# A change to a kernel

A Trainium2 kernel in raw Bass. Each change is traced through the code before it is run; then its result is given, and at the end why.

## The inputs

From the reference program:

~~~python
kernel_name = 'mk_flamingo_gated_d1_seqx_r8_3669c9'
~~~

The reference program's inputs, by name, type and shape:

~~~text
x: float32 [32, 128, 128]
ctx_1024: float32 [32, 120, 128]
mask_SxS2_ik0: int32 [128, 120]
g_xattn: float32 [1]
g_ffn: float32 [1]
L0_xattn_Wq: float32 [128, 128]
L0_xattn_bq: float32 [128]
L0_xattn_Wk: float32 [128, 128]
L0_xattn_bk: float32 [128]
L0_xattn_Wv: float32 [128, 128]
L0_xattn_bv: float32 [128]
L0_xattn_Wo: float32 [128, 128]
L0_xattn_bo: float32 [128]
L0_ffn_gate_w: float32 [128, 8]
L0_ffn_gate_b: float32 [8]
L0_ffn_w1: float32 [8, 128, 512]
L0_ffn_b1: float32 [8, 512]
L0_ffn_w2: float32 [8, 512, 128]
L0_ffn_b2: float32 [8, 128]
~~~

## The kernel

This version passes the check below. Parts that the changes do not touch are left out, as marked.

~~~python
from contextlib import ExitStack
import concourse.bass as bass
from concourse import mybir
F32 = mybir.dt.float32
F32R = mybir.dt.float32r
I32 = mybir.dt.int32
U32 = mybir.dt.uint32
ALU = mybir.AluOpType
ACT = mybir.ActivationFunctionType
AX_X = mybir.AxisListType.X
B, LQ, D = 32, 128, 128
LK = 120
NH, DK = 16, 8
NE, FF = 8, 512
NC = FF // 128
GB = 4
NG = B // GB
HG = 4
NHG = NH // HG
NP = GB * NHG
TOK = GB * LQ
KEYS = GB * LK
EPS = 1e-5
MASKED = -1e30
NR = GB * NG + 6
EXTRAS = {0: (("V", 0), ("Z", 1), ("RANK", -2)), 1: (("PROJ", -1), ("C", 1), None),
          2: (("K", 1), ("Q", 1), ("Z2", -1)), 3: (("GATE", -1), None, None)}
FIRST = ("Z", "C", "K", "Q", "V")
SB = (2, 2, 2, 2)
NB = len(SB)
SB0 = [sum(SB[:b]) for b in range(NB)]
LAST = [SB0[b] + SB[b] for b in range(NB)]
TS = 256
TH = TS // 128
NTB = [(2 * n * TOK + NE * (TS - 1)) // TS for n in SB]
N0 = [sum(NTB[:b]) for b in range(NB + 1)]
NTM = max(NTB)
CAP = max(SB) * TOK
NJ = CAP // TS
ROWS = NE * CAP + NE * TS
NZS = 2
W_B1 = FF + NC * D
W_B2 = W_B1 + NC
WROW = W_B2 + D
NW = 4
NZ = 6
ROUTE_1, ROUTE = 4, 17
R_COUNT = 10
R_POS = 13
NTAB, TAB_AT = 17, 11
NYG = 8
NPT = 8
ZROW = 8 * D
NIT = 48
LEAD = TH + 1
OPENING = ((-2, (0, 1)), (-1, (2,))) if TH == 2 else ((-1, (0, 1)),)
SUBS = [2 * TH * (n + 1) for n in NTB]
CA = NC // TH
PAIRS = 4
DRAIN_PAIRS = {32: 3, 33: 2, 34: 2, 35: 2, 36: 2, 37: 2}
NEVER = 10 ** 6
def round_plan():
    subs, pre, k = {}, {}, 0
    for b in range(NB):
        j, k = 0, max(k, GB * (LAST[b] + 1) + 3)
        if k < NR:
            pre[k - 1] = b
        while j < SUBS[b] and k < NR:
            n = 2 * DRAIN_PAIRS.get(k, PAIRS)
            subs[k] = [(b, i) for i in range(j, min(j + n, SUBS[b]))]
            j, k = j + n, k + 1
    return subs, pre
PLAN, PRE = round_plan()
ROUND_OF = {key: k for k, keys in PLAN.items() for key in keys}
PLANNED = [sum(1 for key in ROUND_OF if key[0] == b) for b in range(NB)]
FIRST_SUB = min(PLAN)
LAST_U = NHG * (FIRST_SUB - 1) + 1
STEPS = [(b, i) for b in range(NB) for i in [o[0] for o in OPENING] + list(range(SUBS[b] // 2))]
STEP = {key: m for m, key in enumerate(STEPS)}
LATE = B + 1
def rows_in(b, i):
    if i < 0:
        return dict(OPENING)[i]
    return (i + LEAD,) if i + LEAD < TH * NTB[b] else ()
def rows_out(i):
    return i - TH if i >= TH else None
ZT_THROUGH = [sum(1 for key in STEPS[:m + 1] if rows_in(*key)) for m in range(len(STEPS))]
YO_THROUGH = [sum(1 for key in STEPS[:m + 1] if rows_out(key[1]) is not None) for m in range(len(STEPS))]
STEP_OF_ROWS = {(b, q): m for m, (b, i) in enumerate(STEPS) for q in rows_in(b, i)}
def step_round(b, i):
    if i < 0:
        return min([k for k, c in PRE.items() if c == b], default=NEVER)
    return ROUND_OF.get((b, 2 * i + 1), NEVER)
LATE_STEP = min(m for m, key in enumerate(STEPS) if step_round(*key) >= LATE)
LATE_U = min(TH * N0[b] + i for b in range(NB) for i in range(TH * NTB[b]) if ROUND_OF.get((b, 2 * i), NEVER) >= LATE)
def late_step(m):
    return m >= LATE_STEP and (m - LATE_STEP) % 2 == 0
def late_u(a):
    return a >= LATE_U and (a - LATE_U) % 2 == 0
def prior(n, late):
    return max([m for m in (n - 1, n - 2) if m >= 0 and late(m) == late(n)], default=None)
def tile_of(n):
    b = max(b for b in range(NB) if N0[b] <= n)
    return b, n - N0[b]
def rows_of(q):
    b, i = tile_of(q // TH)
    return b, TH * i + q % TH
def in_u(n):
    return n % 2 == 1 and n <= LAST_U
def prior_t(n):
    return max([m for m in range(max(n - 3, 0), n) if in_u(m) == in_u(n)], default=-1)
NGATHER = 2 * B
COMBINE_EVERY = max(1, (SUBS[-1] - 16) // (2 * GB * SB0[-1]))
def sb_of(F):
    return max(b for b in range(NB) if SB0[b] <= F)
def entries_of(k):
    G, p = divmod(k, GB)
    found = []
    for one in EXTRAS[p]:
        F = G + one[1] if one else -1
        if one and (0 < F if one[0] in FIRST else 0 <= F) and F < NG:
            found.append((one[0], F))
        else:
            found.append(None)
    return found
def entry_order():
    order = [(name, 0) for name in FIRST]
    for k in range(NR):
        order += [key for key in entries_of(k) if key]
    return {key: n for n, key in enumerate(order)}
ENTRY = entry_order()
def at(group, per_group, k):
    return group * per_group + k
def wait(eng, sem, value):
    if value > 0:
        eng.wait_ge(sem, value)
def build(nc, x, ctx, mask, g_x, g_f, wq, bq, wk, bk, wv, bv, wo, bo, gate_w, gate_b, w1, b1, w2, b2,
          ident, sel, iota, hmask, out):
    with ExitStack() as es:
        def sb(name, shape, dt=F32):
            return es.enter_context(nc.sbuf_tensor(name, shape, dt))
        def ps(name):
            return es.enter_context(nc.psum_tensor(name, [128, 512], F32))
        def sem(name):
            return es.enter_context(nc.semaphore(name))
        zs = [nc.dram_tensor(f"zs{b}", [ROWS, D], F32, kind="Internal").ap() for b in range(NZS)]
        ys = [nc.dram_tensor(f"ys{b}", [NTB[b] * TS, D], F32, kind="Internal").ap() for b in range(NB)]
        wpk = nc.dram_tensor("wpk", [NE, 128, WROW], F32, kind="Internal").ap()
        b2d = nc.dram_tensor("b2d", [NE, D], F32, kind="Internal").ap()
        X = sb("X", [128, B, D])
        ctx_sb = sb("ctx_sb", [LK, B, D])
        I = sb("I", [128, 128])
        I_r = sb("I_r", [128, 128], F32R)
        iota_sb = sb("iota_sb", [128, NE])
        it_i = sb("it_i", [128, NIT], I32)
        it = sb("it", [128, NIT])
        tri_i = sb("tri_i", [128, 128], I32)
        tri = sb("tri", [128, 128], F32R)
        zero = sb("zero", [128, ZROW])
        one_f = sb("one_f", [128, 128])
        jt = sb("jt", [128, NJ])
        ones = sb("ones", [128, 128], F32R)
        ebase = sb("ebase", [128, NE])
        upto = sb("upto", [128, NE, NE])
        hm = sb("hm", [128, HG])
        mbias = sb("mbias", [128, LK])
        mb_r = sb("mb_r", [128, LK], F32R)
        mask_i = sb("mask_i", [128, LK], I32)
        mtmp = sb("mtmp", [128, 4])
        gx = sb("gx", [128, 1])
        gf = sb("gf", [128, 1])
        tx = sb("tx", [128, 1])
        tf = sb("tf", [128, 1])
        wq_sb = sb("wq_sb", [128, NHG, 32])
        wk_sb = sb("wk_sb", [128, NHG, 32])
        bq_raw = sb("bq_raw", [128, NHG])
        bk_raw = sb("bk_raw", [128, NHG])
        bqn = sb("bqn", [128, 1])
        bkn = sb("bkn", [128, 1])
        wv_sb = sb("wv_sb", [128, D])
        bv_sb = sb("bv_sb", [128, 1])
        bvb = sb("bvb", [128, 128])
        wo_sb = sb("wo_sb", [128, D])
        bo_sb = sb("bo_sb", [128, D])
        wg_sb = sb("wg_sb", [128, NE])
        bg_sb = sb("bg_sb", [128, NE])
        b2_sb = sb("b2_sb", [128, NE])
        b2t = sb("b2t", [NE, D])
        eps4 = sb("eps4", [128, GB])
        mhalf4 = sb("mhalf4", [128, GB])
        stat1 = sb("stat1", [128, GB, 6])
        mv1 = sb("mv1", [128, GB, 2])
        rstd1 = sb("rstd1", [128, 2, GB])
        stat2 = sb("stat2", [128, GB, 6])
        mv2 = sb("mv2", [128, GB, 2])
        rstd2 = sb("rstd2", [128, 2, GB])
        z1 = sb("z1", [128, GB, D])
        z2 = sb("z2", [128, 2, GB, D])
        z1T = sb("z1T", [128, TOK])
        cT = sb("cT", [128, KEYS])
        Q = sb("Q", [128, 2, TOK])
        Kb = sb("Kb", [128, 2, HG, KEYS])
        Kt = sb("Kt", [128, KEYS])
        Vm = sb("Vm", [LK, 2, GB * HG, NHG * (32 + DK)])
        oneV = sb("oneV", [LK, NHG, 32])
        nmax = sb("nmax", [128, 4, HG])
        P = sb("P", [128, 4, HG, LK])
        PT = sb("PT", [LK, NPT, HG * LQ])
        orec = sb("orec", [128, LQ])
        OT = sb("OT", [128, TOK])
        xb = sb("xb", [128, GB, D])
        z2T = sb("z2T", [128, TOK])
        gs = sb("gs", [128, GB, NE])
        tot = sb("tot", [128, NE])
        top = sb("top", [128, GB, 8])
        idx = sb("idx", [128, GB, 8], U32)
        idxf = sb("idxf", [128, GB, 2])
        diff = sb("diff", [128, GB])
        ediff = sb("ediff", [128, GB])
        esum = sb("esum", [128, GB])
        prec = sb("prec", [128, GB])
        pw = sb("pw", [128, NG, 2, GB])
        hot = sb("hot", [128, NG, 2, GB, NE])
        Mh = sb("Mh", [128, GB, NE], F32R)
        CU = sb("CU", [128, B + NB, NE], F32R)
        pe8 = sb("pe8", [128, GB, NE])
        pm = sb("pm", [128, 2, GB, NE])
        posf = sb("posf", [128, NG, 2, GB])
        st8 = sb("st8", [128, NE])
        corr = sb("corr", [128, NE])
        hcor = sb("hcor", [128, max(SB) * 2 * GB, NE])
        ycor = sb("ycor", [128, max(SB) * 2 * GB])
        ysum = sb("ysum", [128, max(SB) * 2 * GB])
        ypos = sb("ypos", [128, NG, 2, GB], U32)
        posu = sb("posu", [128, NG, 2, GB], U32)
        tcmp = sb("tcmp", [128, NE, NJ])
        nt8 = sb("nt8", [128, NE])
        tend = sb("tend", [128, NE, NE])
        end8 = sb("end8", [128, NE])
        icmp = sb("icmp", [128, NTM, NE])
        imul = sb("imul", [128, NTM, NE])
        exf = sb("exf", [128, NTM])
        stf = sb("stf", [128, NTM])
        rowa = sb("rowa", [128, NTM])
        rowt = sb("rowt", [128, NTM])
        tab = sb("tab", [128, NB, 2, NTM], I32)
        wbuf = sb("wbuf", [128, NW, WROW])
        zin = sb("zin", [128, NZ, TH, D])
        zT = sb("zT", [128, 2, TS])
        H = sb("H", [128, 2, NC, TS])
        yo = sb("yo", [128, 2, TH, D])
        yg = sb("yg", [128, NYG, D])
        spare = sb("spare", [128, 1])
        Sb = [ps(f"S{g}") for g in range(NHG)]
        Tb = ps("T")
        Eb = ps("E")
        Ob = ps("O")
        Ub = ps("U")
        in_first = sem("in_first")
        in_const = sem("in_const")
        in_x = [sem(f"in_x{r}") for r in range(2)]
        in_ctx = [sem(f"in_ctx{r}") for r in range(3)]
        b2t_done = sem("b2t_done")
        b2d_done = sem("b2d_done")
        wpk_done = sem("wpk_done")
        zs_clear = [sem(f"zs_clear{b}") for b in range(NZS)]
        out_done = sem("out_done")
        prep_dve = sem("prep_dve")
        prep_pool = sem("prep_pool")
        tanh_done = sem("tanh_done")
        const_done = sem("const_done")
        bvo_ready = sem("bvo_ready")
        e_ready = sem("e_ready")
        e_free = sem("e_free")
        s_ready = sem("s_ready")
        s_free = sem("s_free")
        ln1_step = sem("ln1_step")
        rstd1_done = sem("rstd1_done")
        z1_done = sem("z1_done")
        max_done = sem("max_done")
        t_ready = sem("t_ready")
        pt_act = sem("pt_act")
        pt_dve = sem("pt_dve")
        pv_done = sem("pv_done")
        kb_done = sem("kb_done")
        o_free = sem("o_free")
        orec_done = sem("orec_done")
        xb_done = sem("xb_done")
        ln2_step = sem("ln2_step")
        rstd2_done = sem("rstd2_done")
        z2_done = sem("z2_done")
        b2p_ready = sem("b2p_ready")
        route_step = sem("route_step")
        ediff_done = sem("ediff_done")
        pw_step = sem("pw_step")
        table_step = sem("table_step")
        tot_read = sem("tot_read")
        scat = [sem(f"scat{r}") for r in range(2)]
        w_in = [sem(f"w_in{r}") for r in range(NW)]
        z_in = [sem(f"z_in{r}") for r in range(NZ)]
        zt_done = sem("zt_done")
        u_ready = sem("u_ready")
        h_done = sem("h_done")
        y_ready = sem("y_ready")
        yo_done = sem("yo_done")
        y_out = [sem(f"y_out{r}") for r in range(2)]
        yg_in = [sem(f"yg_in{r}") for r in range(NYG)]
        comb_done = sem("comb_done")
        block = es.enter_context(nc.Block())
        N_FIRST = 16 * 8
        N_CONST = 16 * 10
        N_WPK = 16 * (NE + 3)
        X_PARTS = ((GB, 2 * GB), (2 * GB, B))
        C_PARTS = ((0, GB), (GB, 2 * GB), (2 * GB, B))
        def group_x(G):
            return X[:, G * GB:(G + 1) * GB, :]
        def batch_x(G, i):
            return X[:, G * GB + i, :]
        def bank(*key):
            return Sb[ENTRY[key]] if ENTRY[key] < NHG else Eb
        def ready(eng, *key):
            eng.wait_ge(e_ready, ENTRY[key] + 1)
        def freed(eng, *key):
            eng.wait_ge(e_free, ENTRY[key] + 1)
        def copied(eng, n):
            if n >= 0:
                eng.wait_ge(pt_act if n % NHG >= 2 else pt_dve, 2 * (n // NHG) + n % 2 + 1)
        def t_bank(n):
            return Ub if in_u(n) else Tb
        def u_bank(a):
            return Tb if late_u(a) else Ub
        def y_bank(m):
            return Sb[0] if late_step(m) else Ob
        def stores_before(b, i, r):
            return sum(1 for n in range(N0[b] + i) if n % 2 == r)
        def gathers_before(b):
            return 2 * GB * SB0[b]
        @block.sync
        def _(sp):
            sp.dma_start(X[:, 0:GB, :], x[0:GB].rearrange("b q d -> q b d")).then_inc(in_first, 16)
            sp.dma_start(I[:], ident).then_inc(in_first, 16)
            for dst, src in ((wk_sb[:], wk[:, :, 0:32]), (bk_raw[:], bk), (wq_sb[:], wq[:, :, 0:32]), (bq_raw[:], bq),
                             (hm[:], hmask), (wv_sb[:], wv)):
                sp.dma_start(dst, src).then_inc(in_first, 16)
            b0, b1_ = C_PARTS[0]
            sp.dma_start(ctx_sb[:, b0:b1_, :], ctx[b0:b1_].rearrange("b k d -> k b d")).then_inc(in_ctx[0], 16)
            sp.dma_start(mask_i[:], mask).then_inc(in_const, 16)
            for dst, src in ((gx, g_x), (gf, g_f), (bo_sb, bo), (bg_sb, gate_b), (iota_sb, iota)):
                sp.dma_start(dst[:], src.partition_broadcast(128)).then_inc(in_const, 16)
            for dst, src in ((wo_sb[:], wo), (bv_sb[:], bv), (wg_sb[:], gate_w), (b2_sb[:], b2)):
                sp.dma_start(dst, src).then_inc(in_const, 16)
            for r, (b0, b1_) in enumerate(X_PARTS):
                sp.dma_start(X[:, b0:b1_, :], x[b0:b1_].rearrange("b q d -> q b d")).then_inc(in_x[r], 16)
                c0, c1 = C_PARTS[r + 1]
                sp.dma_start(ctx_sb[:, c0:c1, :], ctx[c0:c1].rearrange("b k d -> k b d")).then_inc(in_ctx[r + 1], 16)
            sp.wait_ge(prep_pool, 3)
            for b in range(NZS):
                sp.dma_start(zs[b].rearrange("(p n r) d -> p n (r d)", p=128, r=ZROW // D),
                             zero[:].unsqueeze(1).broadcast_to((128, ROWS // 128 * D // ZROW, ZROW))).then_inc(zs_clear[b], 16)
                if b == 0:
                    sp.dma_start(wpk[:, :, 0:FF], w1).then_inc(wpk_done, 16)
                    for e in range(NE):
                        sp.dma_start(wpk[e, :, FF:W_B1].rearrange("p (c d) -> p c d", c=NC),
                                     w2[e].rearrange("(c p) d -> p c d", p=128)).then_inc(wpk_done, 16)
                    sp.dma_start(wpk[:, :, W_B1:W_B2].rearrange("e p c -> p e c"),
                                 b1.rearrange("p (e c) -> p e c", e=NE)).then_inc(wpk_done, 16)
                    sp.wait_ge(b2t_done, 1)
                    sp.dma_start(b2d, b2t[:]).then_inc(b2d_done, 16)
                    sp.wait_ge(b2d_done, 16)
                    sp.dma_start(wpk[:, :, W_B2:WROW].rearrange("e p d -> p e d"),
                                 b2d.partition_broadcast(128)).then_inc(wpk_done, 16)
            def load_w(n):
                b, i = tile_of(n)
                if i == 0:
                    sp.wait_ge(table_step, NTAB * b + TAB_AT)
                wait(sp, yo_done, TH * (n - NW + 1))
                e = sp.value_load(tab[0:1, b, 1, i:i + 1], min_val=0, max_val=NE - 1)
                sp.dma_start(wbuf[:, n % NW, :], wpk[bass.ds(e, 1)].squeeze(0)).then_inc(w_in[n % NW], 16)
            def load_z(n):
                b, i = tile_of(n)
                if i == 0:
                    for q in range(2):
                        sp.wait_ge(scat[q], 16 * 2 * GB * ((LAST[b] + 1 - q) // 2))
                if n >= NZ:
                    c, j = tile_of(n - NZ)
                    sp.wait_ge(zt_done, ZT_THROUGH[STEP_OF_ROWS[c, TH * j + TH - 1]])
                row = sp.value_load(tab[0:1, b, 0, i:i + 1], min_val=0, max_val=ROWS - TS)
                sp.dma_start(zin[:, n % NZ, :, :], zs[b % NZS][bass.ds(row, TS)].rearrange("(h p) d -> p h d", p=128)
                             ).then_inc(z_in[n % NZ], 16)
            def store(b, i):
                n = N0[b] + i
                sp.wait_ge(yo_done, TH * (n + 1))
                sp.dma_start(ys[b][i * TS:(i + 1) * TS].rearrange("(h p) d -> p h d", p=128),
                             yo[:, n % 2, :, :]).then_inc(y_out[n % 2], 16)
            def result(G):
                sp.wait_ge(comb_done, 2 * GB * (G + 1))
                sp.dma_start(out[G * GB:(G + 1) * GB].rearrange("b q d -> q b d"), group_x(G)).then_inc(out_done, 16)
            sp.wait_ge(wpk_done, N_WPK)
            w_next = z_next = 0
            for b in range(NB):
                for i in range(-1, NTB[b]):
                    if i >= 0:
                        store(b, i)
                    known = N0[b + 1]
                    if b + 1 < NB and ROUND_OF.get((b, 2 * TH * (i + 2) - 1), NEVER) > GB * (LAST[b + 1] + 1) + 1:
                        known = N0[b + 2]
                    if i >= 0 or b == 0:
                        while w_next < min(N0[b] + i + 1 + NW, known):
                            load_w(w_next)
                            w_next += 1
                        while z_next < min(N0[b] + i + 1 + NZ, known):
                            load_z(z_next)
                            z_next += 1
            for G in range(NG):
                result(G)
            sp.wait_ge(out_done, 16 * NG)
        @block.tensor
        def _(pe):
            mm = nc.tensor.matmul
            def entry(*key):
                if ENTRY[key] >= len(FIRST):
                    pe.wait_ge(e_free, ENTRY[key])
                return bank(*key)
            def z_entry(G):
                a = entry("Z", G)
                pe.wait_ge(z1_done, G + 1)
                for i in range(GB):
                    last = nc.tensor.transpose(a[:, i * LQ:(i + 1) * LQ], z1[:, i, :], I[:])
                last.then_inc(e_ready, 1)
            def c_entry(G):
                a = entry("C", G)
                pe.wait_ge(in_ctx[min(G, 2)], 16)
                for i in range(GB):
                    last = nc.tensor.transpose(a[:, i * LK:(i + 1) * LK], ctx_sb[:, G * GB + i, :], I[0:LK, 0:LK])
                last.then_inc(e_ready, 1)
            def k_entry(G):
                a = entry("K", G)
                freed(pe, "C", G)
                mm(a[:, 0:KEYS], wk_sb[:].rearrange("p g r -> p (g r)"), cT[:], start=True, stop=True).then_inc(e_ready, 1)
            def q_entry(G):
                a = entry("Q", G)
                freed(pe, "Z", G)
                mm(a[:], wq_sb[:].rearrange("p g r -> p (g r)"), z1T[:], start=True, stop=True).then_inc(e_ready, 1)
            def v_entry(G):
                a = entry("V", G)
                freed(pe, "C", G)
                for i in range(GB):
                    last = mm(a[0:LK, i * D:(i + 1) * D], cT[:, i * LK:(i + 1) * LK], wv_sb[:], start=True, stop=True)
                last.then_inc(e_ready, 1)
            def add_mask(n):
                if n < NHG:
                    freed(pe, "Q", 0)
                else:
                    pe.wait_ge(s_free, n - NHG + 1)
                mm(Sb[n % NHG][:, 0:HG * LK].rearrange("p (j k) -> p j k", j=HG), I_r[:],
                   mb_r[:].unsqueeze(1).broadcast_to((128, HG, LK)), start=True, stop=False)
            def scores(k):
                G, i = divmod(k, GB)
                if i == 0:
                    freed(pe, "Q", G)
                    pe.wait_ge(kb_done, G + 1)
                for g in range(NHG):
                    r = slice(32 * g, 32 * g + 32)
                    mm(Sb[g][:, 0:HG * LK].rearrange("p (j k) -> p j k", j=HG), Q[r, G % 2, i * LQ:(i + 1) * LQ],
                       Kb[r, G % 2, :, i * LK:(i + 1) * LK], start=False, stop=True,
                       tile_position=(32 * g, 0)).then_inc(s_ready, 1)
            def transposes(n):
                pe.wait_ge(s_free, n + 1)
                copied(pe, prior_t(n))
                for j in range(HG):
                    last = nc.tensor.transpose(t_bank(n)[0:LK, j * LQ:(j + 1) * LQ], P[:, n % 4, j, :], I[:])
                last.then_inc(t_ready, 1)
            begun = {"batches": 0, "step": None}
            def steps_read():
                if begun["step"] is not None:
                    wait(pe, yo_done, YO_THROUGH[begun["step"]])
                    wait(pe, zt_done, ZT_THROUGH[begun["step"]])
            def values(k):
                G, i = divmod(k, GB)
                copied(pe, NHG * k + 1)
                copied(pe, NHG * k + NHG - 1)
                if i == 0:
                    freed(pe, "V", G)
                pe.wait_ge(o_free, k + 1)
                steps_read()
                for g in range(NHG):
                    for j in range(HG):
                        mm(Ob[32 * j:32 * j + 32, 0:LQ], Vm[:, G % 2, i * HG + j, 32 * g:32 * g + 32],
                           PT[:, (NHG * k + g) % NPT, j * LQ:(j + 1) * LQ],
                           start=(g == 0), stop=(g == NHG - 1), tile_position=(0, 32 * j))
            def sums(k):
                steps_read()
                begun["batches"] = k + 1
                for g in range(NHG):
                    for j in range(HG):
                        last = mm(Ob[32 * j:32 * j + 32, LQ:2 * LQ], oneV[:, g, :],
                                  PT[:, (NHG * k + g) % NPT, j * LQ:(j + 1) * LQ],
                                  start=(g == 0), stop=(g == NHG - 1), tile_position=(0, 32 * j))
                last.then_inc(pv_done, 1)
            def proj_entry(G):
                a = entry("PROJ", G)
                pe.wait_ge(o_free, at(G, GB, GB) + 1)
                for i in range(GB):
                    last = mm(a[:, i * D:(i + 1) * D], OT[:, i * LQ:(i + 1) * LQ], wo_sb[:], start=True, stop=True)
                last.then_inc(e_ready, 1)
            def z2_entry(F):
                a = entry("Z2", F)
                pe.wait_ge(z2_done, F + 1)
                for i in range(GB):
                    last = nc.tensor.transpose(a[:, i * LQ:(i + 1) * LQ], z2[:, F % 2, i, :], I[:])
                last.then_inc(e_ready, 1)
            def gate_entry(F):
                a = entry("GATE", F)
                freed(pe, "Z2", F)
                for i in range(GB):
                    last = mm(a[:, i * NE:(i + 1) * NE], z2T[:, i * LQ:(i + 1) * LQ], wg_sb[:], start=True, stop=True)
                last.then_inc(e_ready, 1)
            def rank_entry(F):
                a, c0 = entry("RANK", F), F * GB + sb_of(F)
                pe.wait_ge(route_step, at(F, ROUTE, R_COUNT))
                mm(a[:, 0:GB * NE], tri[:], Mh[:].rearrange("p i e -> p (i e)"), start=True, stop=False)
                last = mm(a[:, 0:GB * NE], ones[:], CU[:, c0:c0 + GB, :].rearrange("p i e -> p (i e)"), start=False,
                          stop=True)
                if F + 1 in LAST:
                    last = mm(a[:, GB * NE:(GB + 1) * NE], ones[:], CU[:, c0 + GB, :], start=True, stop=True)
                last.then_inc(e_ready, 1)
            entries = {"Z": z_entry, "C": c_entry, "K": k_entry, "Q": q_entry, "V": v_entry, "PROJ": proj_entry,
                       "Z2": z2_entry, "GATE": gate_entry, "RANK": rank_entry}
            def first_product(b, i):
                n, a = N0[b] + i // TH, TH * N0[b] + i
                pe.wait_ge(w_in[n % NW], 16 * (n // NW + 1))
                pe.wait_ge(zt_done, ZT_THROUGH[STEP_OF_ROWS[b, TH * (i // TH) + TH - 1]])
                before = prior(a, late_u)
                if before is not None:
                    pe.wait_ge(h_done, CA * (before + 1))
                if a == 0:
                    copied(pe, LAST_U)
                if a == LATE_U:
                    copied(pe, NHG * B - 1)
                for c in range(CA):
                    h = i % TH * CA + c
                    last = mm(u_bank(a)[:, c * TS:(c + 1) * TS], wbuf[:, n % NW, h * 128:(h + 1) * 128],
                              zT[:, n % 2, :], start=True, stop=True)
                last.then_inc(u_ready, 1)
            def y_step(b, i):
                m = STEP[b, i]
                y = y_bank(m)
                before = prior(m, late_step)
                if before is not None:
                    wait(pe, yo_done, YO_THROUGH[before])
                    wait(pe, zt_done, ZT_THROUGH[before])
                if m == LATE_STEP:
                    pe.wait_ge(s_free, NHG * B)
                if not late_step(m):
                    pe.wait_ge(o_free, begun["batches"] + 1)
                    begun["step"] = m
                q = rows_out(i)
                if q is not None:
                    n, h = N0[b] + q // TH, q % TH
                    pe.wait_ge(h_done, NC * (n + 1))
                    for c in range(NC):
                        last = mm(y[:, 2 * 128:3 * 128], H[:, n % 2, c, h * 128:(h + 1) * 128],
                                  wbuf[:, n % NW, FF + c * D:FF + (c + 1) * D], start=(c == 0), stop=(c == NC - 1))
                for q in rows_in(b, i):
                    n, h = N0[b] + q // TH, q % TH
                    c0 = 3 if i != OPENING[0][0] else 2 + (TH * N0[b] + q) % 2
                    pe.wait_ge(z_in[n % NZ], 16 * (n // NZ + 1))
                    last = nc.tensor.transpose(y[:, c0 * 128:(c0 + 1) * 128], zin[:, n % NZ, h, :], I[:])
                last.then_inc(y_ready, 1)
            def pair(keys):
                for b, j in keys:
                    i, q = divmod(j, 2)
                    if q == 1:
                        y_step(b, i)
                    elif i < TH * NTB[b]:
                        first_product(b, i)
            def round_(k):
                ks = PLAN.get(k, [])
                old, new = 0 <= k - 1 < B, k + 1 < B
                first, second, third = entries_of(k)
                if old:
                    transposes(NHG * k - 1)
                if first:
                    entries[first[0]](first[1])
                if old:
                    values(k - 1)
                for g in range(NHG - 1):
                    pair(ks[2 * g:2 * g + 2])
                    if new:
                        add_mask(NHG * (k + 1) + g)
                    if k < B:
                        transposes(NHG * k + g)
                if old:
                    sums(k - 1)
                pair(ks[6:7])
                if second:
                    entries[second[0]](second[1])
                pair(ks[7:8])
                if k in PRE:
                    for i, _ in OPENING:
                        y_step(PRE[k], i)
                if third:
                    entries[third[0]](third[1])
                if new:
                    add_mask(NHG * (k + 1) + NHG - 1)
                    scores(k + 1)
            pe.wait_ge(in_first, N_FIRST)
            z_entry(0)
            c_entry(0)
            pe.wait_ge(prep_dve, 3)
            k_entry(0)
            q_entry(0)
            v_entry(0)
# ... lines 614 to 631 left out
        def _(act):
            def exps(n):
                act.wait_ge(max_done, n + 1)
                wait(act, t_ready, n - 3)
                a = Sb[n % NHG]
                for j in range(HG):
                    ins = nc.scalar.activation(P[:, n % 4, j, :], a[:, j * LK:(j + 1) * LK], ACT.Exp,
                                               bias=nmax[:, n % 4, j:j + 1])
                ins.then_inc(s_free, 1)
            def copy_pt(n):
                act.wait_ge(t_ready, n + 1)
                wait(act, pv_done, n // NHG - 1)
                nc.scalar.copy(PT[:, n % NPT, :], t_bank(n)[0:LK, :]).then_inc(pt_act, 1)
# ... lines 645 to 660 left out
            def hidden(b, i):
                n, a = N0[b] + i // TH, TH * N0[b] + i
                act.wait_ge(u_ready, a + 1)
                if n >= 2:
                    c, j = tile_of(n - 2)
                    act.wait_ge(y_ready, STEP[c, TH * (j + 1) + TH - 1] + 1)
                for c in range(CA):
                    h = i % TH * CA + c
                    nc.scalar.activation(H[:, n % 2, h, :], u_bank(a)[:, c * TS:(c + 1) * TS], ACT.Relu,
                                         bias=wbuf[:, n % NW, W_B1 + h:W_B1 + h + 1]).then_inc(h_done, 1)
            def pair(keys):
                for b, j in keys:
                    i, q = divmod(j, 2)
                    if q == 0 and i < TH * NTB[b]:
                        hidden(b, i)
# ... lines 676 to 713 left out
        def _(pool):
            def rstd(mv, r, done, G):
                nc.gpsimd.tensor_tensor(r[:, 0, :], mv[:, :, 1], eps4[:], ALU.add).then_inc(done, 1)
                pool.wait_ge(done, at(G, 2, 1))
                nc.gpsimd.tensor_tensor(r[:, 1, :], r[:, 0, :], mhalf4[:], ALU.pow).then_inc(done, 1)
            def normalise(dst, G, mv, r, done, r_done):
                pool.wait_ge(r_done, at(G, 2, 2))
                for i in range(GB):
                    ins = nc.gpsimd.tensor_scalar(dst[:, i, :], batch_x(G, i), mv[:, i, 0:1], r[:, 1, i:i + 1],
                                                  ALU.subtract, ALU.mult)
                ins.then_inc(done, 1)
            def masked_keys(G):
                freed(pool, "K", G)
                if G >= 2:
                    pool.wait_ge(s_ready, NP * (G - 1))
                for j in range(HG):
                    ins = nc.gpsimd.tensor_scalar(Kb[:, G % 2, j, :], Kt[:], hm[:, j:j + 1], None, ALU.mult)
                ins.then_inc(kb_done, 1)
            def residual_base(G):
                if G >= 1:
                    freed(pool, "PROJ", G - 1)
                nc.gpsimd.tensor_tensor(xb[:], group_x(G), bo_sb[:].unsqueeze(1).broadcast_to((128, GB, D)),
                                        ALU.add).then_inc(xb_done, 1)
            def scatter(F, part, parts):
                if part == 0:
# ... lines 739 to 741 left out
                    elif F in SB0:
                        for q in range(NZ):
                            pool.wait_ge(z_in[q], 16 * sum(1 for n in range(N0[b - NZS + 1]) if n % NZ == q))
                    pool.wait_ge(z2_done, F + 1)
                    pool.wait_ge(route_step, at(F, ROUTE, R_POS))
# ... lines 747 to 753 left out
            def gather(n):
                i, k = divmod(n, 2)
                b = sb_of(i // GB)
                if n == 2 * GB * SB0[b]:
                    pool.wait_ge(table_step, NTAB * (b + 1))
                    for q in range(2):
                        pool.wait_ge(y_out[q], 16 * stores_before(b, NTB[b], q))
                wait(pool, comb_done, n - NYG + 1)
                nc.gpsimd.indirect_dma_start(
                    out=yg[:, n % NYG, :], out_offset=None, in_=ys[b],
                    in_offset=bass.IndirectOffsetOnAxis(ap=ypos[:, i // GB, k, i % GB:i % GB + 1], axis=0),
                ).then_inc(yg_in[n % NYG], 16)
            def round_(k):
                G, p = divmod(k, GB)
                F = G - 2 if p else G - 3
# ... lines 769 to 816 left out
        def _(dve):
            v = nc.vector
            def apart():
                v.memset(spare[0:1, :], 0.0)
            def stats(stat, mv, G, step):
                for i in range(GB):
                    ins = v.bn_stats(stat[:, i, :], batch_x(G, i))
                ins.then_inc(step, 1)
                dve.wait_ge(step, at(G, 2, 1))
                apart()
                for i in range(GB):
                    ins = v.bn_aggr(mv[:, i, :], stat[:, i, :])
                ins.then_inc(step, 1)
            def values_in(G):
                if G == 0:
                    freed(dve, "Q", 0)
                ready(dve, "V", G)
                a = bank("V", G)
                ins = v.tensor_copy(Vm[:, G % 2, :, :].rearrange("p b (g c) -> p (b g) c", g=NHG)[:, :, 0:DK],
                                    a[0:LK, :].rearrange("p (h d) -> p h d", d=DK))
                ins.then_inc(e_free, 1)
            def keys_in(G):
                ready(dve, "K", G)
                wait(dve, kb_done, G)
                v.tensor_scalar(Kt[:], bank("K", G)[:, 0:KEYS], bkn[:, 0:1], None, ALU.add).then_inc(e_free, 1)
            def z2_in(F):
                ready(dve, "Z2", F)
                v.tensor_copy(z2T[:], bank("Z2", F)[:]).then_inc(e_free, 1)
            def row_max(n):
                dve.wait_ge(s_ready, n + 1)
                if n >= 4:
                    dve.wait_ge(s_free, n - 3)
                v.tensor_reduce(nmax[:, n % 4, :], Sb[n % NHG][:, 0:HG * LK].rearrange("p (j k) -> p j k", j=HG),
                                AX_X, ALU.max, negate=True).then_inc(max_done, 1)
            def copy_pt(n):
                dve.wait_ge(t_ready, n + 1)
                wait(dve, pv_done, n // NHG - 1)
                v.tensor_copy(PT[:, n % NPT, :], t_bank(n)[0:LK, :]).then_inc(pt_dve, 1)
            def unload(k):
                dve.wait_ge(pv_done, k + 1)
                G, i = divmod(k, GB)
                v.reciprocal(orec[:], Ob[:, LQ:2 * LQ]).then_inc(orec_done, 1)
                dve.wait_ge(orec_done, k + 1)
                if i == 0 and G >= 1:
                    ready(dve, "PROJ", G - 1)
                v.tensor_tensor(OT[:, i * LQ:(i + 1) * LQ], Ob[:, 0:LQ], orec[:], ALU.mult).then_inc(o_free, 1)
            def residual(G):
                ready(dve, "PROJ", G)
                dve.wait_ge(xb_done, G + 1)
                v.tensor_tensor(group_x(G), bank("PROJ", G)[:].rearrange("p (i d) -> p i d", i=GB), xb[:],
                                ALU.add).then_inc(e_free, 1)
            def route(F, part):
                count = [(0, 0, ROUTE_1, R_COUNT, R_COUNT, R_POS)[part]]
                def then(ins, needed=True):
                    count[0] += 1
                    ins.then_inc(route_step, 1)
                    if needed:
                        dve.wait_ge(route_step, at(F, ROUTE, count[0]))
# ... lines 875 to 924 left out
            def table(b):
                NT, BG = NTB[b], SB[b]
                count = [0]
                def then(ins, needed=True):
                    count[0] += 1
                    ins.then_inc(table_step, 1)
                    if needed:
                        dve.wait_ge(table_step, NTAB * b + count[0])
# ... lines 933 to 946 left out
                then(v.tensor_reduce(stf[:, 0:NT], imul[:, 0:NT, :], AX_X, ALU.add))
                then(v.scalar_tensor_tensor(rowa[:, 0:NT], exf[:, 0:NT], float(CAP // TS), it[:, 0:NT], ALU.mult, ALU.add))
                then(v.tensor_scalar(tab[:, b, 1, 0:NT], exf[:, 0:NT], float(NE - 1), None, ALU.min), False)
                then(v.tensor_tensor(rowt[:, 0:NT], rowa[:, 0:NT], stf[:, 0:NT], ALU.subtract))
                then(v.tensor_scalar(tab[:, b, 0, 0:NT], rowt[:, 0:NT], float(TS), float(TS), ALU.mult, ALU.add))
                then(v.tensor_tensor(st8[:], end8[:], nt8[:], ALU.subtract))
                then(v.scalar_tensor_tensor(corr[:], st8[:], float(TS), ebase[:], ALU.mult, ALU.subtract))
                gs_of = slice(SB0[b], SB0[b] + BG)
                m = BG * 2 * GB
# ... lines 956 to 961 left out
            def y_step(b, i):
# ... lines 963 to 966 left out
                if rows:
                    n, h = N0[b] + rows[-1] // TH, rows[-1] % TH
                    wait(dve, u_ready, TH * (n - 1))
                    if len(rows) == 2 and TH == 2:
# ... lines 971 to 977 left out
                if q is not None:
                    n, h = N0[b] + q // TH, q % TH
                    wait(dve, y_out[n % 2], 16 * stores_before(b, q // TH, n % 2))
                    v.tensor_tensor(yo[:, n % 2, h, :], y[:, 2 * 128:3 * 128], wbuf[:, n % NW, W_B2:WROW],
                                    ALU.add).then_inc(yo_done, 1)
            def step(keys):
                for b, j in keys:
                    i, q = divmod(j, 2)
                    if q == 1:
                        y_step(b, i)
            def combine(m):
                i, k = divmod(m, 2)
                G, r = divmod(i, GB)
                dve.wait_ge(yg_in[m % NYG], 16 * (m // NYG + 1))
                if k:
                    dve.wait_ge(comb_done, m)
                v.scalar_tensor_tensor(batch_x(G, r), yg[:, m % NYG, :], pw[:, G, k, r:r + 1], batch_x(G, r),
                                       ALU.mult, ALU.add).then_inc(comb_done, 1)
# ... lines 996 to 1040 left out
            def made(ins, needed=True):
                done[0] += 1
                ins.then_inc(prep_dve, 1)
                if needed:
                    dve.wait_ge(prep_dve, done[0])
# ... lines 1046 to 1070 left out
            made(v.tensor_scalar(tri[:], tri_i[:], 0.0, None, ALU.is_gt), False)
            v.tensor_scalar(ebase[:], it[:, 0:NE], float(CAP), float(TS), ALU.mult, ALU.add)
            v.tensor_scalar(jt[:], it[:, 0:NJ], float(TS), None, ALU.mult)
            made(v.tensor_tensor(upto[:], it[:, 0:NE].unsqueeze(1).broadcast_to((128, NE, NE)),
                                 it[:, 0:NE].unsqueeze(2).broadcast_to((128, NE, NE)), ALU.is_le))
# ... lines 1076 to 1095 left out
def kernel(x, ctx_1024, mask_SxS2_ik0, g_xattn, g_ffn, L0_xattn_Wq, L0_xattn_bq, L0_xattn_Wk, L0_xattn_bk,
# ... lines 1097 to 1103 left out
    def stacked(w):
        return np.ascontiguousarray(np.transpose(np.asarray(w)[rows], (2, 0, 1)))
    def stacked_bias(b):
        return np.ascontiguousarray(np.asarray(b)[rows].T)
# ... lines 1108 to 1127 left out
    for name, v in arrays.items():
        named[f"in_{name}"] = v
        args.append(nc.dram_tensor(f"in_{name}", v.shape, mybir.dt.from_np(v.dtype), kind="ExternalInput").ap())
    out = nc.dram_tensor("out_0", (B, LQ, D), F32, kind="ExternalOutput").ap()
# ... lines 1132 to 1135 left out
~~~

## The check

Each version is built for the chip and then run in the instruction-level simulator with its race detector on. The run must end, and the outputs must be finite and agree with the reference within bounds. A version can fail by a data race, a semaphore race, a deadlock, NaN or inf, wrong values, a read of memory that it has not written, or a refusal by the build. The simulator fills memory that was never written with NaN and refuses most reads of bytes that still belong to an earlier tile.

## Change 1, to the kernel above

~~~diff
--- before.py
+++ after.py
@@ -26,11 +26,11 @@
 EXTRAS = {0: (("V", 0), ("Z", 1), ("RANK", -2)), 1: (("PROJ", -1), ("C", 1), None),
           2: (("K", 1), ("Q", 1), ("Z2", -1)), 3: (("GATE", -1), None, None)}
 FIRST = ("Z", "C", "K", "Q", "V")
-SB = (2, 2, 2, 2)
+SB = (4, 2, 2)
 NB = len(SB)
 SB0 = [sum(SB[:b]) for b in range(NB)]
 LAST = [SB0[b] + SB[b] for b in range(NB)]
-TS = 256
+TS = 128
 TH = TS // 128
 NTB = [(2 * n * TOK + NE * (TS - 1)) // TS for n in SB]
 N0 = [sum(NTB[:b]) for b in range(NB + 1)]
@@ -42,8 +42,8 @@
 W_B1 = FF + NC * D
 W_B2 = W_B1 + NC
 WROW = W_B2 + D
-NW = 4
-NZ = 6
+NW = 5
+NZ = 8
 ROUTE_1, ROUTE = 4, 17
 R_COUNT = 10
 R_POS = 13
@@ -404,13 +404,12 @@
                     known = N0[b + 1]
                     if b + 1 < NB and ROUND_OF.get((b, 2 * TH * (i + 2) - 1), NEVER) > GB * (LAST[b + 1] + 1) + 1:
                         known = N0[b + 2]
-                    if i >= 0 or b == 0:
-                        while w_next < min(N0[b] + i + 1 + NW, known):
-                            load_w(w_next)
-                            w_next += 1
-                        while z_next < min(N0[b] + i + 1 + NZ, known):
-                            load_z(z_next)
-                            z_next += 1
+                    while w_next < min(N0[b] + i + 1 + NW, known):
+                        load_w(w_next)
+                        w_next += 1
+                    while z_next < min(N0[b] + i + 1 + NZ, known):
+                        load_z(z_next)
+                        z_next += 1
             for G in range(NG):
                 result(G)
             sp.wait_ge(out_done, 16 * NG)
~~~

### Trace

1. The diff, in order.
   - `SB = (4, 2, 2)`: NB, SB0, LAST, CAP, NTB, N0, the plan, `ys`, `tab`, `CU`, `hcor`, `ycor`, `ysum`.
   - `TS = 128`: TH, OPENING, LEAD, CA, NJ, `tcmp`, `jt`, `zT`, `H`, `yo`, `zin`, and the column splits of U/T.
   - `NW = 5`, `NZ = 8`: slots of `wbuf` and `zin`, semaphores `w_in` and `z_in`.
   - The guard `if i >= 0 or b == 0` around both load loops on the sync queue goes; no wait goes with it.

2. Constants. NTB = (4096+1016)//128 = 39, then (2048+1016)//128 = 23 twice. N0 = [0,39,62,85], NTM = 39 (NIT is 48), CAP = 2048, NJ = 16, ROWS = 16384+1024 = 17408. SB0 = [0,4,6], LAST = [4,6,8]. TH = 1, LEAD = 2, OPENING = ((-1,(0,1)),), CA = 4, SUBS = [80,48,48]. The clear of `zs` needs 17408/128·128/1024 = 17, whole.

3. Space. Everything before `wbuf` adds to about 141,000 bytes per partition (X and ctx 32,768, Vm 20,480, PT 16,384, Kb 15,360 the largest). `wbuf` is 5·4624 = 23,120, `zin` 4096, `zT` 1024, `H` 4096, `yo` 1024, `yg` 4096. The total is near 178,400 against roughly 208 KiB usable, as the Trainium skill's SBUF page gives it. PSUM still has eight banks, and semaphores stay below the 256 on the core, of which some are reserved.

4. Row table. Is any row beyond `max_val = ROWS - TS` = 17280? An expert holds at most 2048 rows, since a token's two experts differ. For an unused tail tile exf = 8, so rowt = 128 + i − tiles_used. Block 0: i ≤ 38 and tiles_used ≥ 32 give 134, and 134·128+128 = 17280, exactly the maximum. Blocks 1 and 2: 22−16 = 6 gives the same. The weight index is clamped to 7.

5. The plan. Block 0 begins at k = 4·5+3 = 23 with pre[22]. Rounds 23 to 31 take 72 subs, round 32 takes 6, round 33 takes 2. Block 1: k = max(34,31) = 34, pre[33], four subs in each of 34 to 37, 16 in all. Block 2 gets k = 38, nothing. PLANNED = [80,16,0]. The former plan also left one block part-planned and one unplanned, so that shape is not new. FIRST_SUB = 23, LAST_U = 89.

6. Banks U and T. Does a product meet a transpose? Transposes 89 and below with odd n use Ub; `a == 0` waits `copied(pe, 89)`, pt_dve ≥ 46. LATE_U: block 0's products end at sub 76, round 32, so the first late one is a = 39 in round 34. It goes to Tb after `copied(pe, 127)`, pt_act ≥ 64, and the `prior_t` chain covers the earlier copies. a = 40 waits for 38, a = 41 for 39. Each product fills 4·128 = 512 columns, one bank.

7. Banks O and S0. LATE_STEP is (0,39), m = 40, round 33, to Sb[0] after s_free ≥ 128; masks and scores are over by then. m = 41, the opening of block 1, uses Ob; prior is 39, and o_free ≥ 33 is met by the initial count plus 32 unloads. m = 42 has prior 40. Earlier, `steps_read` keeps `values` and `sums` behind the y reads.

8. The `zT` slots with odd N0. Opening of block 1: q = 0 is n = 39, column block 2+39%2 = 3; q = 1 is n = 40, block 2. Column block follows n%2, as do the slots of `zT`. The DVE wait is u_ready ≥ TH·(40−1) = 39, so products 37 and 38 have read both slots. Step (1,0) brings n = 41 and waits for 40, covering product 39. At step i of block 0, row i+2 waits u_ready ≥ i+1. The DVE copy itself for two rows and TH = 1 is partly left out.

9. `H` and `yo`. `hidden` for n waits on STEP[c, j+1] of tile n−2, which is the step that outputs that tile; n = 40 gives (0,39). h_done is 4 per tile: `CA * (before + 1)` and `NC * (n + 1)` agree. In block 0 up to step 38, PE's y_step i needs hidden(i−1), which product i already waited for in U, so no new cycle arises there. `yo` slot n%2 waits for stores of equal parity.

10. Sync loads. After store(0,i) the loops reach w = i+5 and z = i+8. `load_w(i+5)` waits yo_done ≥ i+1, just met; `load_z(i+8)` waits for tile i's transpose copy, done earlier. Both are satisfied whenever reached. Slot reuse is therefore after the last reader, and each `w_in`/`z_in` increment has one DMA in flight.

11. Crossing into block 1. Condition: ROUND_OF[(0,2(i+2)−1)] > 29, true from i = 27. The first crossing is load_z(39) at i = 31, waiting scat ≥ 384 on both. Could that starve DVE of y_out and freeze scatter(5)? The step before it is in round 31, and the nominal opening for this LAST is round 30, which would itself need these scatters. The former crossing was allowed above 21 with its opening in round 22; the offset from LAST is the same. Pool's own round order is left out.

12. The removed guard. At b = 1, i = −1 the limits are 44 and 47; at b = 0, i = 38 they were 39+5 and 39+8 with known = 62. The loops run zero times. At the b = 1 to b = 2 edge, known = 85 from i = 7 because sub 17 is NEVER, so i = −1 of block 2 again adds nothing. The hunk is harmless here.

13. Reuse of zs[0]. scatter(6) has b = 2 and waits `z_in` for all n < N0[1] = 39. load_z(38) is issued after store(0,30), round 30, before that scatter needs it. Clearing covers zs[0] and zs[1]. `ys` is separate per block.

14. Remaining sizes. rank_entry: c0 = 28+2 = 30 for F = 7, plus GB = 34, inside CU's 35. F = 3, 5, 7 emit totals. Table: m = 32 for block 0, and `hcor` has 32. COMBINE_EVERY = max(1, 32//48) = 1; 48 earlier combines may not all fit in block 2's steps, and the loop that takes the rest is left out. NYG back-pressure works on comb_done alone.

15. Weighing. No printed line gives a race, a cycle, a bound violation or a size refusal. The riskiest new access is the opening copy for block 1 into both `zT` slots with swapped parity in round 33; `wait(dve, u_ready, TH * (n - 1))` and the `2 + (TH * N0[b] + q) % 2` column close it. What remains is unseen code in the DVE step and the pool's gather order. The forecast is a pass.

Verdict before the run: it passes the check (chance of passing: 84 in 100).

### Result

The version passed the check. It also gave the right result on a Trainium2 chip.

## Why change 1 passed

A near version deadlocked:

~~~text
DeadlockException: Deadlock detected!
simulate(): machine quiescent with 11 timeline(s) still parked — deadlock:
  Core 0: PE waits for SP, SP waits for DVE, DVE waits for PE.
  Core 0: PE is stuck at I-5358 (Matmult, kernel.py:568): z_in7 (Sem157) is 32 and must be >= 48. SP I-928 (DMACopy, kernel.py:388) would add 16, but comes 37 instructions after I-820, where SP is stuck; 8 more instructions would add to it.
  Core 0: SP is stuck at I-820 (DMACopy, kernel.py:393): yo_done (Sem162) is 23 and must be >= 24. DVE I-10798 (TensorTensor, kernel.py:981) would add 1, but comes 31 instructions after I-10752, where DVE is stuck; 68 more instructions would add to it.
[cut]
~~~

From that version to this one:

~~~diff
--- before.py
+++ after.py
@@ -27,5 +27,5 @@
           2: (("K", 1), ("Q", 1), ("Z2", -1)), 3: (("GATE", -1), None, None)}
 FIRST = ("Z", "C", "K", "Q", "V")
-SB = (2, 2, 2, 2)
+SB = (4, 2, 2)
 NB = len(SB)
 SB0 = [sum(SB[:b]) for b in range(NB)]
@@ -405,11 +405,10 @@
                     if b + 1 < NB and ROUND_OF.get((b, 2 * TH * (i + 2) - 1), NEVER) > GB * (LAST[b + 1] + 1) + 1:
                         known = N0[b + 2]
-                    if i >= 0 or b == 0:
-                        while w_next < min(N0[b] + i + 1 + NW, known):
-                            load_w(w_next)
-                            w_next += 1
-                        while z_next < min(N0[b] + i + 1 + NZ, known):
-                            load_z(z_next)
-                            z_next += 1
+                    while w_next < min(N0[b] + i + 1 + NW, known):
+                        load_w(w_next)
+                        w_next += 1
+                    while z_next < min(N0[b] + i + 1 + NZ, known):
+                        load_z(z_next)
+                        z_next += 1
             for G in range(NG):
                 result(G)
~~~

SP serves its queue in order, so the first z tile of a block must be loaded before that block's first `store`. The code decides this.

Near version: `NTB` is 23 per block. PE waits for z_in7 ≥ 48, tile 23, the first of block 1. SP waits for yo_done ≥ 24, which is `store(1, 0)`. Block 0's 48 subs fill rounds 15 to 20, so `ROUND_OF.get(...)` never exceeds `GB * (LAST[b + 1] + 1) + 1` = 21. `known` stays 23, and `if i >= 0 or b == 0` skips loading at i = -1 of block 1. The load therefore stands behind a store that needs its data.

Here block 0 has 39 tiles and 80 subs in rounds 23 to 33, against a threshold of 29. `known` becomes 62 from i = 27, and `load_z(39)` is issued after `store(0, 31)`. Into block 2, `known` is 85 from i = 7. Without the guard the i = -1 trip would also load before the store, but with these counts it issues nothing; `SB` already protects. Either edit alone: not run.

The kernel before the change kept the guard safely: 64 subs reach round 22, above 21, at i = 13.

The trace in hindsight. Steps 11 and 12 decided it: `load_z(39)` at i = 31, with both block edges already crossed before i = -1. Step 5 is false in "Block 2 gets k = 38": `GB * (LAST[b] + 1) + 3` gives 39, still outside NR = 38, so the plan is unchanged. Step 15 named the opening copy into `zT` as riskiest; the near run points to the load order at the block edge.

Steps 8, 11, 13 and 14 leaned on left-out DVE, Pool or combine lines. The pass settles their doubts for the simulator, including whether `scatter(5)` could starve, and the chip gave the right result.

To carry over. When tile counts or block sizes change under an in-order load and store queue, check at each block edge that the next block's first load is issued before the store that needs it, and recompute any lookahead condition tied to a round plan.
